# First-iteration schedule moved: value projection to slot 1, input transposes, routing logits, projection tiles, root and sigmoids to later slots, Pool normalisation interleaved with masking

A Trainium2 kernel in raw Bass, reviewed for correctness before it was run.

## The reference

~~~python
import numpy as np
import jax
import jax.numpy as jnp
def _softmax(x, axis=-1):
    return jax.nn.softmax(x, axis=axis)
def _gelu(x):
    return jax.nn.gelu(x, approximate=True)
def _silu(x):
    return jax.nn.silu(x)
def _sigmoid(x):
    return jax.nn.sigmoid(x)
def _layernorm(x, axis=-1, eps=1e-05):
    m = jnp.mean(x, axis=axis, keepdims=True)
    v = jnp.var(x, axis=axis, keepdims=True)
    return (x - m) / jnp.sqrt(v + eps)
def _scatter_add(tgt, idx, src, axis=0):
    return tgt.at[idx].add(src)
def _segment_sum(src, seg, n):
    return jax.ops.segment_sum(src, seg, n)
kernel_name = 'mk_prb_d1_jaxref_r8_b3f696'
def setup_inputs(seed: int=0):
    np.random.seed(seed)
    _w = jnp.asarray
    def _L0_attn_setup():
        import jax, jax.numpy as jnp
        import numpy as np
        B, S, DM = (2, 256, 128)
        H, F = (16, 16)
        DH = DM // H
        EPS = 1e-09
        X_NORM = float(np.sqrt(np.sqrt(F)))
        X2_NORM = float(np.sqrt(F))
        def feature_map(x):
            x2 = (x[..., :, None] * x[..., None, :]).reshape(*x.shape[:-1], F * F)
            x2 = x2 / jnp.sqrt(jnp.asarray(2.0, x.dtype))
            ones = jnp.ones_like(x[..., :1])
            return jnp.concatenate([ones, x / X_NORM, x2 / X2_NORM], axis=-1)
        key = jax.random.key(seed)
        k0, k1, k2, k3, k4 = jax.random.split(key, 5)
        hidden_states = jax.random.normal(k0, (B, S, DM), dtype=jnp.float32)
        scale = 1.0 / np.sqrt(DM)
        Wq = jax.random.normal(k1, (DM, H * F), dtype=jnp.float32) * scale
        Wk = jax.random.normal(k2, (DM, H * F), dtype=jnp.float32) * scale
        Wv = jax.random.normal(k3, (DM, H * DH), dtype=jnp.float32) * scale
        Wo = jax.random.normal(k4, (H * DH, DM), dtype=jnp.float32) * scale
        return {'hidden_states': hidden_states, 'Wq': Wq, 'Wk': Wk, 'Wv': Wv, 'Wo': Wo}
    _L0_attn_in = _L0_attn_setup()
    def _L0_ffn_setup():
        import jax, jax.numpy as jnp
        import numpy as np
        H = 128
        I = 64
        E = 8
        K = 2
        SI = I * 2
        B, S = (2, 128)
        def _mlp(x, gw, uw, dw):
            return jax.nn.silu(x @ gw.T) * (x @ uw.T) @ dw.T
        key = jax.random.key(seed)
        ks = jax.random.split(key, 9)
        s = 0.02
        return {'x': jax.random.normal(ks[0], (B, S, H), jnp.float32), 'gate_w': jax.random.normal(ks[1], (E, H), jnp.float32) * s, 'lb_bias': jnp.zeros((E,), jnp.float32), 'expert_gate_w': jax.random.normal(ks[2], (E, I, H), jnp.float32) * s, 'expert_up_w': jax.random.normal(ks[3], (E, I, H), jnp.float32) * s, 'expert_down_w': jax.random.normal(ks[4], (E, H, I), jnp.float32) * s, 'shared_gate_w': jax.random.normal(ks[5], (SI, H), jnp.float32) * s, 'shared_up_w': jax.random.normal(ks[6], (SI, H), jnp.float32) * s, 'shared_down_w': jax.random.normal(ks[7], (H, SI), jnp.float32) * s}
    _L0_ffn_in = _L0_ffn_setup()
    _d = {'L0_attn_hidden_states': _L0_attn_in['hidden_states'], 'L0_attn_Wq': _L0_attn_in['Wq'], 'L0_attn_Wk': _L0_attn_in['Wk'], 'L0_attn_Wv': _L0_attn_in['Wv'], 'L0_attn_Wo': _L0_attn_in['Wo'], 'L0_ffn_gate_w': _L0_ffn_in['gate_w'], 'L0_ffn_lb_bias': _L0_ffn_in['lb_bias'], 'L0_ffn_expert_gate_w': _L0_ffn_in['expert_gate_w'], 'L0_ffn_expert_up_w': _L0_ffn_in['expert_up_w'], 'L0_ffn_expert_down_w': _L0_ffn_in['expert_down_w'], 'L0_ffn_shared_gate_w': _L0_ffn_in['shared_gate_w'], 'L0_ffn_shared_up_w': _L0_ffn_in['shared_up_w'], 'L0_ffn_shared_down_w': _L0_ffn_in['shared_down_w']}
    _x0 = _d['L0_attn_hidden_states']
    _d['L0_attn_hidden_states'] = jax.random.normal(jax.random.fold_in(jax.random.key(seed), 1), (16, 512, 128), dtype=_x0.dtype)
    del _x0
    return _d
def reference(L0_attn_hidden_states, L0_attn_Wq, L0_attn_Wk, L0_attn_Wv, L0_attn_Wo, L0_ffn_gate_w, L0_ffn_lb_bias, L0_ffn_expert_gate_w, L0_ffn_expert_up_w, L0_ffn_expert_down_w, L0_ffn_shared_gate_w, L0_ffn_shared_up_w, L0_ffn_shared_down_w):
    def _L0_attn_ref(hidden_states, Wq, Wk, Wv, Wo):
        import jax, jax.numpy as jnp
        import numpy as np
        B, S, DM = (2, 256, 128)
        H, F = (16, 16)
        DH = DM // H
        EPS = 1e-09
        X_NORM = float(np.sqrt(np.sqrt(F)))
        X2_NORM = float(np.sqrt(F))
        def feature_map(x):
            x2 = (x[..., :, None] * x[..., None, :]).reshape(*x.shape[:-1], F * F)
            x2 = x2 / jnp.sqrt(jnp.asarray(2.0, x.dtype))
            ones = jnp.ones_like(x[..., :1])
            return jnp.concatenate([ones, x / X_NORM, x2 / X2_NORM], axis=-1)
        b, s, _ = hidden_states.shape
        q = (hidden_states @ Wq).reshape(b, s, H, F).transpose(0, 2, 1, 3)
        k = (hidden_states @ Wk).reshape(b, s, H, F).transpose(0, 2, 1, 3)
        v = (hidden_states @ Wv).reshape(b, s, H, DH).transpose(0, 2, 1, 3)
        q = feature_map(q)
        k = feature_map(k)
        qk = jnp.einsum('bhsd,bhtd->bhst', q, k)
        qk = jnp.tril(qk)
        qkv = jnp.einsum('bhst,bhtv->bhsv', qk, v)
        denom = jnp.einsum('bhsd,bhsd->bhs', q, jnp.cumsum(k, axis=2))
        out = qkv / (denom[..., None] + EPS)
        out = out.transpose(0, 2, 1, 3).reshape(b, s, H * DH)
        return out @ Wo
    def _L0_ffn_ref(x, gate_w, lb_bias, expert_gate_w, expert_up_w, expert_down_w, shared_gate_w, shared_up_w, shared_down_w):
        import jax, jax.numpy as jnp
        import numpy as np
        H = 128
        I = 64
        E = 8
        K = 2
        SI = I * 2
        B, S = (2, 128)
        def _mlp(x, gw, uw, dw):
            return jax.nn.silu(x @ gw.T) * (x @ uw.T) @ dw.T
        b, s, h = x.shape
        xf = x.reshape(-1, h)
        logits = xf @ gate_w.T + lb_bias
        scores = jax.nn.sigmoid(logits.astype(jnp.float32))
        topw, topi = jax.lax.top_k(scores, K)
        topw = (topw / (topw.sum(-1, keepdims=True) + 1e-08)).astype(x.dtype)
        out = jnp.zeros_like(xf)
        for e in range(E):
            m = topi == e
            sel = m.any(axis=-1)
            cnt = m.sum()
            wmean = (topw * m).sum() / jnp.maximum(cnt, 1).astype(topw.dtype)
            y = _mlp(xf, expert_gate_w[e], expert_up_w[e], expert_down_w[e])
            out = out + jnp.where(sel[:, None], y * wmean, jnp.zeros((), x.dtype))
        out = out.reshape(b, s, h)
        out = out + _mlp(x, shared_gate_w, shared_up_w, shared_down_w)
        return out
    x = L0_attn_hidden_states
    xn = _layernorm(x, axis=-1)
    x = x + _L0_attn_ref(xn, L0_attn_Wq, L0_attn_Wk, L0_attn_Wv, L0_attn_Wo) + _L0_ffn_ref(xn, L0_ffn_gate_w, L0_ffn_lb_bias, L0_ffn_expert_gate_w, L0_ffn_expert_up_w, L0_ffn_expert_down_w, L0_ffn_shared_gate_w, L0_ffn_shared_up_w, L0_ffn_shared_down_w)
    return x
_drawn_inputs = setup_inputs
def setup_inputs(seed=0):
    import zlib
    import numpy as np
    out = dict(_drawn_inputs(seed))
    spreads = {'L0_ffn_lb_bias': (0.0, 0.8)}
    factors = {'L0_ffn_gate_w': 8.0,
     'L0_ffn_expert_gate_w': 8.0,
     'L0_ffn_expert_up_w': 8.0,
     'L0_ffn_expert_down_w': 8.0,
     'L0_ffn_shared_gate_w': 8.0,
     'L0_ffn_shared_up_w': 8.0,
     'L0_ffn_shared_down_w': 8.0}
    for name, (base, spread) in spreads.items():
        noise = np.random.default_rng([zlib.crc32(name.encode()), seed]).standard_normal(out[name].shape)
        drawn = base * np.exp(spread * noise) if base else spread * noise
        out[name] = jnp.asarray(drawn.astype(out[name].dtype))
    for name, factor in factors.items():
        out[name] = (out[name] * factor).astype(out[name].dtype)
    return out
~~~

## The kernel before

This version passed the check below.

Parts that the change does not touch are left out, as marked.

~~~python
import concourse.bass as bass
from concourse import mybir
from contextlib import ExitStack
NB, S, D = 16, 512, 128
H, F, DV = 16, 16, 8
E, I = 8, 64
P = 128
NC = S // P
NT = NB * NC
GROUP = 4
NG = H // GROUP
UNITS = GROUP + 1
SLOTS = NG * UNITS
OCT = 8
NOCT = H // OCT
TILES = E * I // P + 1
HID = TILES * P
PARTS = 3
Q_SLOTS = (0, 1, 2, 0, 1, 0)
K_SLOTS = (0, 0, 0, 1, 1, 2)
KROWS = F * len(Q_SLOTS)
VW = 32
LN_EPS, TOP_EPS, ATT_EPS = 1e-5, 1e-8, 1e-9
MASKS = 2 * GROUP + 1
PAIRS, QUADS, HALVES = NB // 2, NB // 4, 2
X_GROUPS = ((0, 1), (1, 4), (4, PAIRS))
PAIR_SLOT = (None, 0, 1, 2, 8, 9, 10, 11)
LOGIT_SLOT = (1, 3, 10, 12)
V_SLOT, PROJECT_SLOTS = 5, (6, 7, 13, 14)
ROOT_SLOT = 5
SEL_SLOT = 1
SIGMOID_SLOT = (8, 14)
POOL_CHUNKS = (1, 1, 1)
WQ, WK, WV = 0, H * F, 2 * H * F
GATE = WV + H * DV
UP = GATE + HID
WCOLS = UP + HID
def moe_attention_program(nc, x, w_in, w_v, w_o, w_down, w_route, route_bias, out):
    fp32, bf16, fp32r, i32 = mybir.dt.float32, mybir.dt.bfloat16, mybir.dt.float32r, mybir.dt.int32
    ALU, ACT, AX = mybir.AluOpType, mybir.ActivationFunctionType, mybir.AxisListType
    ctx = ExitStack()
    with ctx:
        def sb(name, shape, dt=fp32):
            return ctx.enter_context(nc.sbuf_tensor(name, shape, dt))
        def sem(name):
            return ctx.enter_context(nc.semaphore(name))
        def scratch(name, shape, dt=fp32):
            return nc.dram_tensor(name, shape, dt, kind="Internal").ap()
        sums_d = scratch("sums", [DV + 1, H, S])
        recip_d = scratch("recip", [H, S])
        sel_d = scratch("choices", [NB, E, S], bf16)
        xnT = sb("xnT", [P, NB * S])
        wts = sb("wts", [P, 2, UNITS, 1024])
        q_st = sb("q_stack", [KROWS, NOCT, OCT, S], bf16)
        k_st = sb("k_stack", [KROWS, NOCT, OCT, S], bf16)
        qk_parts = sb("qk_parts", [P, 2 * NOCT, PARTS, S], bf16)
        rest = sb("rest", [P, 2, S])
        w_hi, w_lo = sb("w_hi", [P, WCOLS], fp32r), sb("w_lo", [P, WCOLS], fp32r)
        wv_s, wo_s = sb("wv", [P, H * DV]), sb("wo", [P, D])
        wd_s = sb("wd", [P, TILES, D])
        wr_s, bias_s = sb("wr", [P, VW]), sb("route_bias_s", [P, E])
        xa_hi, xa_lo = sb("xa_hi", [P, S], fp32r), sb("xa_lo", [P, S], fp32r)
        xb_hi, xb_lo = sb("xb_hi", [P, S], fp32r), sb("xb_lo", [P, S], fp32r)
        xv = sb("xv", [P, S])
        vp = sb("v_padded", [P, NC, H, VW])
        raw = sb("raw_sums", [P, NG, S])
        w_raw = raw[:].rearrange("p g s -> p (g s)")[:, 0:WCOLS]
        num, rec, cum, att = sb("num", [P, S]), sb("rec", [P, S]), sb("cum", [P, S]), sb("att", [P, S])
        den, denr, count = sb("den", [P, S // OCT]), sb("denr", [P, S // OCT]), sb("count", [P, S // OCT])
        count_i = sb("count_i", [P, S // OCT], i32)
        ones = sb("ones", [P, S])
        sil = sb("sil", [P, 2, S])
        hid = sb("hid", [P, TILES, S])
        xres, y = sb("xres", [P, NC, D]), sb("y", [P, NC, D])
        ident = sb("ident", [P, P])
        sel = sb("sel", [P, NB, E, NC])
        selT = sb("selT", [P, QUADS, P], bf16)
        chosen = sb("chosen", [P, TILES - 1, S], bf16)
        logit = sb("logit", [P, NT, E])
# ... lines 80 to 87 left out
        ps_s = ctx.enter_context(nc.psum_tensor("ps_s", [P, 2, 1024], fp32))
        ps_av = ctx.enter_context(nc.psum_tensor("ps_av", [P, S], fp32))
        ps_x = [ctx.enter_context(nc.psum_tensor(f"ps_x{n}", [P, S], fp32)) for n in range(3)]
        (B_VT, B_G0, B_U0, B_G1, B_V, B_U1, B_G2, B_U2, B_G3, B_U3, B_G4, B_U4,
         B_Q0, B_K0, B_Q1, B_K1, B_OUT) = (ps_x[n % 3] for n in range(1, 18))
        B_G, B_U, B_P = (B_G0, B_G1, B_G2, B_G3, B_G4), (B_U0, B_U1, B_U2, B_U3, B_U4), (B_Q0, B_K0, B_Q1, B_K1)
        x_in = [sem(f"x_in{g}") for g in range(len(X_GROUPS))]
        wp_in, wp_hi, wp_split, xn_pool_step, xn_pool = (sem(n) for n in (
            "wp_in", "wp_hi", "wp_split", "xn_pool_step", "xn_pool"))
# ... lines 97 to 100 left out
        biased = sem("biased")
        var_ready, sqrt_ready, xnT_ready, logits_ps, logits_ready = (sem(n) for n in (
            "var_ready", "sqrt_ready", "xnT_ready", "logits_ps", "logits_ready"))
        scores_e, route_step, per_e_ready, wmean_ps, wd_ready = (sem(n) for n in (
            "scores_e", "route_step", "per_e_ready", "wmean_ps", "wd_ready"))
# ... lines 106 to 117 left out
        gate_ps, up_ps, silu_ready, hid_ready = sem("gate_ps"), sem("up_ps"), sem("silu_ready"), sem("hid_ready")
        v_ps, vp_ready = sem("v_ps"), sem("vp_ready")
        qk_ps, part0_ready, rest_ready, part1_ready, part2_ready = (sem(n) for n in (
            "qk_ps", "part0_ready", "rest_ready", "part1_ready", "part2_ready"))
# ... lines 122 to 126 left out
        STACK_DMAS = 2 * len(Q_SLOTS)
# ... lines 128 to 130 left out
        def batch_cols(b):
            return bass.ds(b * S, S) if not isinstance(b, int) else slice(b * S, b * S + S)
        def tile_bank(b, t):
            if isinstance(b, int) and b == 0:
                return ps_s[:, t // 2, (t % 2) * S:(t % 2 + 1) * S]
            return B_P[t][:]
        def group_of(k):
            return next(g for g, (k0, k1) in enumerate(X_GROUPS) if k0 <= k < k1)
        def normalised(b, by_pool):
            counts = [POOL_CHUNKS[group_of(a // 2)] for a in range(b + 1)]
            return sum(n if by_pool else NC - n for n in counts)
        def rows_of(t, b):
            return t[bass.ds(b, 1)].rearrange("a (c p) d -> p (a c) d", p=P)
        @block.sync
        def _(sp):
            for g, (k0, k1) in enumerate(X_GROUPS):
                sp.dma_start(xnT[:, 2 * k0 * S:2 * k1 * S].rearrange("p (k d) -> p k d", d=D),
                             x[2 * k0:2 * k1].rearrange("b (c p) d -> p (b c) d", p=P)).then_inc(x_in[g], 16)
# ... lines 149 to 154 left out
            def stacks(b, o):
                if not isinstance(b, int) or b > 0:
                    sp.wait_ge(scores_ready, (b - 1) * SLOTS + 2 * UNITS * (o + 1))
                    sp.sem_inc(turns, 1)
# ... lines 159 to 171 left out
            def iteration(i, attend, experts, project):
# ... lines 173 to 175 left out
                if experts:
                    if not isinstance(f, int) or f > 0:
                        sp.wait_ge(y_ready, f)
                        sp.sem_inc(turns, 1)
# ... lines 180 to 190 left out
                    sp.dma_start(den[:], sums_d[DV].rearrange("h (k s) -> (h k) s", s=S // OCT)).then_inc(den_in, 16)
                    if not isinstance(f, int) or f > 0:
                        sp.wait_ge(num_sum, f)
                    sp.dma_start(num[:], sums_d[0:DV].rearrange("d h s -> h d s")).then_inc(num_in, 16)
                    sp.wait_ge(recip_ready, f + 1)
                    sp.dma_start(recip_d.rearrange("h (k s) -> (h k) s", s=S // OCT), denr[:]).then_inc(recip_out, 16)
                    sp.wait_ge(recip_out, f * 16 + 16)
                    if not isinstance(f, int) or f > 0:
                        sp.wait_ge(att_ready, f)
                    sp.dma_start(rec[:], recip_d.unsqueeze(1).to_broadcast([H, DV, S])).then_inc(rec_in, 16)
# ... lines 201 to 219 left out
        def _(pool):
# ... lines 221 to 225 left out
            nc.gpsimd.memset(wr_s[:, E:VW], 0.0).then_inc(const_step, 1)
            nc.gpsimd.memset(ident[:], 0.0).then_inc(const_step, 1)
            nc.gpsimd.memset(vp[:], 0.0).then_inc(const_step, 1)
            nc.gpsimd.memset(ones[:], 1.0).then_inc(const_step, 1)
            pool.wait_ge(const_step, 4)
            nc.gpsimd.affine_select(out=ident[:], in_=ident[:], compare_op=ALU.not_equal, fill=1.0, base=0,
                                    pattern=[[-1, P]], channel_multiplier=1).then_inc(consts, 1)
            nc.gpsimd.memset(vp[:, :, :, DV:DV + 1], 1.0).then_inc(consts, 1)
            nc.gpsimd.iota(order[:], pattern=[[-1, E]], base=E, channel_multiplier=0,
                           allow_small_or_imprecise_dtypes=True).then_inc(consts, 1)
            nc.gpsimd.iota(count_i[:], pattern=[[1, S // OCT]], base=0, channel_multiplier=S // OCT).then_inc(consts, 1)
            def mask(b, u):
                g, j = divmod(u, UNITS)
                w = wts[:, g % 2, j, :]
                pool.wait_ge(squares_ready, b * SLOTS + u + 1)
                pool.sem_inc(turns, 1)
                keep = dict(compare_op=ALU.is_ge, fill=0.0, base=0, channel_multiplier=-1)
                if j < GROUP:
                    v = w.rearrange("p (a n) -> p a n", a=2)[:, :, 0:P]
                    nc.gpsimd.affine_select(out=v, in_=v, pattern=[[0, 2], [1, P]], **keep).then_inc(masked, 1)
                    v = w[:, 1024 - P:1024]
                    nc.gpsimd.affine_select(out=v, in_=v, pattern=[[1, P]], **keep).then_inc(masked, 1)
                else:
                    v = w.rearrange("p (a n) -> p a n", a=GROUP)[:, :, 0:P]
                    nc.gpsimd.affine_select(out=v, in_=v, pattern=[[0, GROUP], [1, P]], **keep).then_inc(masked, 1)
            def normalise(k):
                pool.wait_ge(rstd_ready, group_of(k) + 1)
                if k >= 2:
                    pool.wait_ge(xt_ready, 2 * (k - 1))
                for b in (2 * k, 2 * k + 1):
                    for c in range(NC - POOL_CHUNKS[group_of(k)], NC):
                        row = b * NC + c
                        to = xn[b % 4][:, c, :]
                        step(nc.gpsimd.tensor_tensor(to, xnT[:, row * D:row * D + D],
                                                     mean[:, row:row + 1].to_broadcast([P, D]), ALU.subtract), xn_pool_step)
                        nc.gpsimd.tensor_tensor(to, to, rstd[:, row:row + 1].to_broadcast([P, D]),
                                                ALU.mult).then_inc(xn_pool, 1)
            normalise(0)
            pool.wait_ge(w_in_sem, 16 * 6)
            cols = slice(GATE, WCOLS)
            nc.gpsimd.tensor_copy(w_hi[:, cols], w_raw[:, cols]).then_inc(w_split_hi, 1)
            pool.wait_ge(w_split_hi, 1)
            nc.gpsimd.tensor_tensor(w_lo[:, cols], w_raw[:, cols], w_hi[:, cols].bitcast(fp32),
                                    ALU.subtract).then_inc(w_split, 1)
            def iteration(i):
                for u in range(SLOTS):
                    mask(i, u)
            for k in range(*X_GROUPS[1]):
                normalise(k)
            for u in range(SLOTS):
                mask(0, u)
                for k in range(*X_GROUPS[2]):
                    if PAIR_SLOT[k] == u + 2:
                        normalise(k)
            with pool.Fori(1, NB) as i:
                iteration(i)
        @block.scalar
        def _(act):
            def root(g):
                rows = slice(2 * NC * X_GROUPS[g][0], 2 * NC * X_GROUPS[g][1])
                act.wait_ge(var_ready, g + 1)
                nc.scalar.activation(tmp[:, rows], var[:, rows], ACT.Sqrt).then_inc(sqrt_ready, 1)
            def transposed(k):
                for b in (2 * k, 2 * k + 1):
                    act.wait_ge(xt_ready, b + 1)
                    nc.scalar.activation(xnT[:, batch_cols(b)], ps_x[b % 2][:], ACT.Copy).then_inc(xnT_ready, 1)
            def quad_out(q):
                act.wait_ge(quad_ps, q + 1)
                nc.scalar.activation(quad_logits, ps_x[2][:], ACT.Copy).then_inc(quad_ready, 1)
            def logits_out(q):
                act.wait_ge(logits_ps, q + 1)
                nc.scalar.activation(
                    logit[:, 4 * q * NC:4 * (q + 1) * NC, :].rearrange("p (b c) e -> p c b e", c=NC),
                    ps_x[2][:].rearrange("p (c b w) -> p c b w", b=4, w=VW)[:, :, :, 0:E], ACT.Copy).then_inc(logits_ready, 1)
            def sigmoids(h):
                rows = slice(h * NT // HALVES, (h + 1) * NT // HALVES)
                act.wait_ge(biased, h + 1)
                nc.scalar.activation(score[:, rows, :], logit[:, rows, :], ACT.Sigmoid).then_inc(scores_e, 1)
            def square(b, u):
                g, j = divmod(u, UNITS)
                act.wait_ge(scores_ready, b * SLOTS + u + 1)
                if j == 0 and not (isinstance(b, int) and b == 0 and g < 2):
                    act.wait_ge(av_ready, b * NG + g - 1)
                nc.scalar.activation(wts[:, g % 2, j, :], ps_s[:, u % 2, :], ACT.Square, bias=1.0,
                                     scale=0.25).then_inc(squares_ready, 1)
            def sums_out_of_psum(b, g):
                act.wait_ge(av_ready, b * NG + g + 1)
                if g == 0 and not (isinstance(b, int) and b == 0):
                    act.wait_ge(sums_out, b * (16 * GROUP))
                nc.scalar.activation(raw[:, g, :], ps_av[:], ACT.Copy).then_inc(raw_ready, 1)
            def silu(b, j):
                act.wait_ge(gate_ps, b * TILES + j + 1)
                if j >= 2:
                    act.wait_ge(hid_ready, b * TILES + j - 1)
                elif not (isinstance(b, int) and b == 0):
                    act.wait_ge(hid_ready, b * TILES)
                elif j == 0:
                    act.wait_ge(table_ready, 1)
                nc.scalar.activation(sil[:, j % 2, :], B_G[j][:], ACT.Silu).then_inc(silu_ready, 1)
            def part0(b, t):
                act.wait_ge(qk_ps, b * 4 + t + 1)
                if not (isinstance(b, int) and b == 0):
                    act.wait_ge(stack_in[t // 2], b * (16 * STACK_DMAS))
                nc.scalar.activation(qk_parts[:, t, 0, :], tile_bank(b, t), ACT.Copy).then_inc(part0_ready, 1)
            def v_out(b):
                act.wait_ge(v_ps, b + 1)
                if not (isinstance(b, int) and b == 0):
                    act.wait_ge(av_ready, b * NG)
                else:
                    act.wait_ge(consts, 4)
                nc.scalar.activation(vp[:].rearrange("p c h w -> p (c h) w")[:, :, 0:DV],
                                     B_V[:].rearrange("p (k d) -> p k d", d=DV), ACT.Copy).then_inc(vp_ready, 1)
            def iteration(i, attend, experts, project):
                f, n = i - 1, i + 1
                first, final = (isinstance(i, int) and i == k for k in (0, NB))
                if final:
                    sums_out_of_psum(f, NG - 1)
                project_slots = PROJECT_SLOTS if first else (11, 12, 13, 14)
                for u in range(SLOTS):
                    if attend:
                        square(i, u)
                    if first:
                        for q, slot in enumerate(LOGIT_SLOT):
                            if u == slot:
                                quad_out(q)
                            if u == slot + 1:
                                logits_out(q)
                        if u in PAIR_SLOT:
                            transposed(PAIR_SLOT.index(u))
                        if u in SIGMOID_SLOT:
                            sigmoids(SIGMOID_SLOT.index(u))
                    if u == SEL_SLOT and isinstance(i, int) and i == 1:
                        act.wait_ge(selT_ps, 1)
                        nc.scalar.activation(selT[:].rearrange("p q n -> p (q n)"), ps_x[0][:],
                                             ACT.Copy).then_inc(selT_ready, 1)
                    if experts and u in (1, 3, 5, 7, 9):
                        silu(f, (u - 1) // 2)
                    if u == 4 and experts and not final:
                        sums_out_of_psum(f, NG - 1)
                    if u == (V_SLOT if first else 4) and attend:
                        v_out(i)
                    if first and u == ROOT_SLOT:
                        root(2)
                    if attend and u in (9, 14, 19):
                        if first and u == 9:
                            act.wait_ge(w_split, 1)
                        sums_out_of_psum(i, u // UNITS - 1)
# ... lines 373 to 388 left out
        def _(dve):
# ... lines 390 to 402 left out
            def mean_and_rstd(g):
                r = slice(2 * NC * X_GROUPS[g][0], 2 * NC * X_GROUPS[g][1])
                dve.wait_ge(stats_step, r.stop)
                nc.vector.tensor_tensor(m1[:, r], stat[:, r, 1], stat[:, r, 4], ALU.subtract).then_inc(rstd_step, 1)
# ... lines 407 to 411 left out
                step(nc.vector.scalar_tensor_tensor(var[:, r], m2[:, r], 1.0 / D, m1[:, r], ALU.mult, ALU.add), rstd_step)
                nc.vector.tensor_scalar(var[:, r], var[:, r], LN_EPS, None, ALU.add).then_inc(var_ready, 1)
                step(nc.vector.tensor_scalar(mean[:, r], mean[:, r], 0.5, None, ALU.mult), rstd_step)
                dve.wait_ge(sqrt_ready, g + 1)
                step(nc.vector.reciprocal(rstd[:, r], tmp[:, r]), rstd_step)
# ... lines 417 to 420 left out
                dve.wait_ge(rstd_ready, g + 1)
            def normalise(k):
                if k >= 2:
                    dve.wait_ge(xt_ready, 2 * (k - 1))
# ... lines 425 to 429 left out
            def split_x(b, hi, lo, hi_sem, lo_sem):
                nc.vector.tensor_scalar(hi[:], xnT[:, batch_cols(b)], 1.0, None, ALU.mult).then_inc(hi_sem, 1)
                dve.wait_ge(hi_sem, b + 1)
                nc.vector.tensor_tensor(lo[:], xnT[:, batch_cols(b)], hi[:].bitcast(fp32),
                                        ALU.subtract).then_inc(lo_sem, 1)
            def split_tile(b, t):
                r = rest[:, t % 2, :]
                dve.wait_ge(part0_ready, b * 4 + t + 1)
                if t >= 2:
                    dve.wait_ge(part2_ready, b * 4 + t - 1)
                elif not (isinstance(b, int) and b == 0):
                    dve.wait_ge(part2_ready, b * 4 + t - 1)
                nc.vector.tensor_tensor(r, tile_bank(b, t), qk_parts[:, t, 0, :], ALU.subtract).then_inc(rest_ready, 1)
# ... lines 443 to 447 left out
            def hidden(b, j):
                dve.wait_ge(up_ps, b * TILES + j + 1)
                dve.wait_ge(silu_ready, b * TILES + j + 1)
                if j == 0 and not (isinstance(b, int) and b == 0):
                    dve.wait_ge(out_ps, b)
                nc.vector.tensor_tensor(hid[:, j, :], B_U[j][:], sil[:, j % 2, :], ALU.mult).then_inc(hid_ready, 1)
# ... lines 454 to 458 left out
            def copy_xv(b):
                if not isinstance(b, int) or b > 0:
                    dve.wait_ge(v_ps, b)
                nc.vector.tensor_scalar(xv[:], xnT[:, batch_cols(b)], 1.0, None, ALU.mult).then_inc(xv_ready, 1)
            def add_route_bias(h):
                dve.wait_ge(logits_ready, (h + 1) * QUADS // HALVES)
                rows = slice(h * NT // HALVES, (h + 1) * NT // HALVES)
                nc.vector.tensor_tensor(logit[:, rows, :], logit[:, rows, :],
                                        bias_s[:].unsqueeze(1).to_broadcast([P, NT // HALVES, E]),
                                        ALU.add).then_inc(biased, 1)
            def routing(h):
# ... lines 470 to 488 left out
                nc.vector.tensor_scalar(
                    sel[:, h * NB // HALVES:(h + 1) * NB // HALVES].rearrange("p b e c -> p b c e"),
                    r.rearrange("p (b c) e -> p b c e", c=NC), 1.0, None, ALU.mult).then_inc(sel_ready, 1)
            def route_weights(h):
                rows = slice(h * NT // HALVES, (h + 1) * NT // HALVES)
# ... lines 494 to 507 left out
            def mean_weights():
                dve.wait_ge(wmean_ps, 1)
                nc.vector.tensor_copy(wmean[:], B_Q1[:, 0:2 * E].rearrange("p (a e) -> p a e", a=2)).then_inc(wmean_copied, 1)
                dve.wait_ge(wmean_copied, 1)
                step(nc.vector.tensor_scalar(wmean[:, 1, :], wmean[:, 1, :], 1.0, None, ALU.max), route_step)
                step(nc.vector.reciprocal(wmean[:, 1, :], wmean[:, 1, :]), route_step)
                step(nc.vector.tensor_tensor(wmean[:, 0, :], wmean[:, 0, :], wmean[:, 1, :], ALU.mult), route_step)
            def weigh_down():
                dve.wait_ge(w_in_sem, 16 * 6)
                for e in range(E):
                    r = slice(I * (e % 2), I * (e % 2) + I)
                    nc.vector.tensor_scalar(wd_s[r, e // 2, :], wd_s[r, e // 2, :], wmean[r, 0, e:e + 1], None,
                                            ALU.mult).then_inc(wd_ready, 1)
            def token_counts():
                dve.wait_ge(consts, 4)
                step(nc.vector.tensor_single_scalar(count_i[:], count_i[:], S - 1, ALU.bitwise_and), route_step)
                step(nc.vector.tensor_copy(count[:], count_i[:]), route_step)
                step(nc.vector.tensor_scalar(count[:], count[:], 1.0, None, ALU.add), route_step)
            def prepare_group(g):
                dve.wait_ge(x_in[g], 16)
                for k in range(*X_GROUPS[g]):
                    statistics(k)
                if g == 2:
                    add_route_bias(0)
                mean_and_rstd(g)
                for k in range(*X_GROUPS[g]):
                    normalise(k)
                    if g == 2 and k - X_GROUPS[2][0] < 2:
                        split_tile(1, k - X_GROUPS[2][0])
            def iteration(i, attend, experts, project):
                f, n = i - 1, i + 1
# ... lines 539 to 542 left out
                if experts:
# ... lines 544 to 551 left out
                    dve.wait_ge(den_in, f * 16 + 16)
                    if not isinstance(f, int) or f > 0:
                        dve.wait_ge(recip_out, f * 16)
                    nc.vector.scalar_tensor_tensor(den[:], den[:], 2 * ATT_EPS, count[:], ALU.add,
# ... lines 556 to 560 left out
                if attend:
                    if experts:
                        dve.wait_ge(up_ps, f * TILES + TILES)
                    split_x(i, xa_hi, xa_lo, xa_hi_ready, xa_ready)
                if not experts:
                    prepare_group(2)
                    routing(0)
# ... lines 568 to 578 left out
                if experts:
# ... lines 580 to 583 left out
                    dve.wait_ge(rec_in, f * 16 + 16)
                    if not isinstance(f, int) or f > 0:
                        dve.wait_ge(out_ps, f)
                    nc.vector.tensor_tensor(att[:], cum[:], rec[:], ALU.mult).then_inc(att_ready, 1)
# ... lines 588 to 592 left out
                if experts:
                    dve.wait_ge(out_ps, f + 1)
                    dve.wait_ge(xres_in, f * 16 + 16)
                    if not isinstance(f, int) or f > 0:
                        dve.wait_ge(y_out, f * 16)
                    nc.vector.tensor_tensor(y[:], B_OUT[:].rearrange("p (c d) -> p c d", d=D), xres[:],
# ... lines 599 to 601 left out
            mean_and_rstd(0)
            normalise(0)
            dve.wait_ge(wp_in, 16)
            split_weights(slice(0, GATE), wp_hi, wp_split)
# ... lines 606 to 619 left out
        def _(pe):
# ... lines 621 to 630 left out
            def routing_logits(q):
                pe.wait_ge(xnT_ready, 4 * q + 4)
                if q == 0:
                    pe.wait_ge(w_in_sem, 16 * 6)
                else:
                    pe.wait_ge(logits_ready, q)
                for j in range(4):
                    last = nc.tensor.matmul(ps_x[2][32 * j:32 * j + VW, :], wr_s[:], xnT[:, batch_cols(4 * q + j)],
# ... lines 639 to 653 left out
            def scores(b, u):
                g, j = divmod(u, UNITS)
                o = g // 2
                if not (isinstance(b, int) and b == 0 and u < 2):
                    pe.wait_ge(squares_ready, b * SLOTS + u - 1)
                if u % (2 * UNITS) == 0:
# ... lines 660 to 665 left out
                if j < GROUP:
                    chunk(g * GROUP + j, 0, ps[:, 0:512])
                    chunk(g * GROUP + j, 1, ps[:, 512:896])
                    last = chunk(g * GROUP + j, 3, ps[:, 896:1024])
                else:
                    for jj in range(GROUP):
                        last = chunk(g * GROUP + jj, 2, ps[:, jj * 256:(jj + 1) * 256])
                last.then_inc(scores_ready, 1)
            AV = ((0, 0, 512), (1, 512, 896), (3, 896, 1024), (2, None, None))
            def weighted(b, g, n):
                key, lo, hi = AV[n]
                if n == 0:
                    pe.wait_ge(masked, b * (NG * MASKS) + (g + 1) * MASKS)
                    if not (isinstance(b, int) and b == 0 and g == 0):
                        pe.wait_ge(raw_ready, b * NG + g)
                    if g == 0:
                        pe.wait_ge(vp_ready, b + 1)
                for j in range(GROUP):
                    w = wts[:, g % 2, j, lo:hi] if key != 2 else wts[:, g % 2, GROUP, j * 256:(j + 1) * 256]
                    last = nc.tensor.matmul(ps_av[32 * j:32 * j + VW, key * P:S], vp[:, key, g * GROUP + j, :], w,
                                            start=(n == 0), stop=(n == 3))
# ... lines 687 to 691 left out
                three(B_U[j][:], UP + j * P, xa_hi, xa_lo).then_inc(up_ps, 1)
            def down_chunk(b, c):
                tok = slice(c * P, (c + 1) * P)
                for j in range(TILES):
                    nc.tensor.matmul(B_OUT[:, tok], hid[:, j, tok], wd_s[:, j, :], start=(c == 0 and j == 0),
                                     stop=False, skip_group_check=True)
            def attention_out(b):
                pe.wait_ge(att_ready, b + 1)
                for c in range(NC):
                    tok = slice(c * P, (c + 1) * P)
                    last = nc.tensor.matmul(B_OUT[:, tok], att[:, tok], wo_s[:], start=False, stop=(c == NC - 1),
                                            skip_group_check=True)
                last.then_inc(out_ps, 1)
            def iteration(i, attend, experts, project):
                f, n = i - 1, i + 1
                first, second, final = (isinstance(i, int) and i == k for k in (0, 1, NB))
                project_slots = PROJECT_SLOTS if first else (11, 12, 13, 14)
                if final:
                    for j in range(GROUP):
                        weighted(f, NG - 1, j)
                for u in range(SLOTS):
                    g, j = divmod(u, UNITS)
                    if attend:
                        scores(i, u)
                    if experts:
                        if u == 0:
                            pe.wait_ge(xa_ready, f + 1)
                            if not final:
                                pe.wait_ge(rest_ready, i * 4 + 4)
                            three(B_VT[:], WV, xa_hi, xa_lo).then_inc(vt_ps, 1)
                        if u == 1:
                            pe.wait_ge(y_ready, f)
                            gate(f, 0)
                        if u == 2:
                            if final:
                                pe.wait_ge(hid_ready, f * TILES)
                            else:
                                pe.wait_ge(rest_ready, i * 4 + 3)
                            if second:
                                pe.wait_ge(selT_ready, 1)
                            up(f, 0)
                        if u == 3:
                            pe.wait_ge(cum_ready, f + 1)
                            gate(f, 1)
                    if first:
                        for q, slot in enumerate(LOGIT_SLOT):
                            if u == slot:
                                if q == 2:
                                    pe.wait_ge(rest_ready, 4 + 2)
                                routing_logits(q)
                            if u == slot + 1:
                                transpose_logits(q)
                        if u in PAIR_SLOT:
                            if PAIR_SLOT.index(u) == X_GROUPS[2][0]:
                                pe.wait_ge(rest_ready, 4 + 1)
                            transpose_pair(PAIR_SLOT.index(u))
                    if u == (V_SLOT if first else 4) and attend:
                        if first:
                            pe.wait_ge(logits_ready, 2)
                        else:
                            pe.wait_ge(silu_ready, f * TILES + 1)
                        pe.wait_ge(xv_ready, i + 1)
                        for c in range(NC):
                            last = nc.tensor.matmul(B_V[:, c * P:(c + 1) * P], xv[:, c * P:(c + 1) * P], wv_s[:],
                                                    start=True, stop=True)
                        last.then_inc(v_ps, 1)
                    if experts:
                        if u == 5:
                            pe.wait_ge(hid_ready, f * TILES + 1)
                            up(f, 1)
                            pe.wait_ge(silu_ready, f * TILES + 2)
                            gate(f, 2)
                        if u == 6:
                            if attend:
                                pe.wait_ge(vp_ready, i + 1)
                            else:
                                pe.wait_ge(silu_ready, f * TILES + 1)
                            up(f, 2)
                        if u == 7:
                            pe.wait_ge(hid_ready, f * TILES + 2)
                            gate(f, 3)
                        if u == 8:
                            pe.wait_ge(silu_ready, f * TILES + 3)
                            up(f, 3)
                        if u == 9:
                            pe.wait_ge(hid_ready, f * TILES + 3)
                            gate(f, 4)
                        if u == 10:
                            pe.wait_ge(silu_ready, f * TILES + 4)
                            up(f, 4)
                    if project and u in project_slots:
                        t = project_slots.index(u)
                        if t == 1 and second:
                            pe.wait_ge(per_e_ready, HALVES)
                            pe.wait_ge(hid_ready, TILES)
                            for h in range(HALVES):
                                last = nc.tensor.matmul(B_Q1[:, 0:2 * E], ones[:, 0:P],
                                                        per_e[:, h].rearrange("p a e -> p (a e)"),
                                                        start=(h == 0), stop=(h == HALVES - 1))
                            last.then_inc(wmean_ps, 1)
                        if t == 0:
                            pe.wait_ge(xb_ready, n + 1)
                            if experts:
                                pe.wait_ge(hid_ready, f * TILES + 4)
                            else:
                                pe.wait_ge(xnT_ready, 2 * X_GROUPS[1][1])
                        if t == 1:
                            if experts:
                                pe.wait_ge(silu_ready, f * TILES + 5)
                            else:
                                pe.wait_ge(vp_ready, 1)
                        if t == 2:
                            if experts:
                                pe.wait_ge(hid_ready, f * TILES + 5)
                                if second:
                                    pe.wait_ge(wmean_copied, 1)
                            else:
                                pe.wait_ge(xnT_ready, NB)
                        if t == 3:
                            pe.wait_ge(rest_ready, n * 4 + 1)
                        project_tile(n, t)
                    if experts and u >= 15 and u < 15 + NC:
                        if u == 15:
                            if project:
                                pe.wait_ge(rest_ready, n * 4 + 2)
                            if second:
                                pe.wait_ge(wd_ready, E)
                            pe.wait_ge(hid_ready, f * TILES + TILES)
                            pe.wait_ge(hid_masked, f * (TILES - 1) + TILES - 1)
                        down_chunk(f, u - 15)
                    if j > 0:
                        if g == 0 and experts and not final:
                            weighted(f, NG - 1, j - 1)
                        elif g > 0 and attend:
                            weighted(i, g - 1, j - 1)
                    if second and u == SEL_SLOT:
                        pe.wait_ge(sel_ready, HALVES)
                        pe.wait_ge(rest_ready, i * 4 + 3)
                        for q in range(QUADS):
                            last = nc.tensor.transpose(
                                ps_x[0][:, q * P:(q + 1) * P],
                                sel[:, 4 * q:4 * q + 4].rearrange("p b e c -> p (b e c)"), ident[:])
                        last.then_inc(selT_ps, 1)
                    if experts and u == SLOTS - 1:
                        attention_out(f)
            transpose_pair(0)
            pe.wait_ge(wp_split, 1)
            pe.wait_ge(xb_ready, 1)
            for t in range(4):
                project_tile(0, t)
            pe.wait_ge(rest_ready, 4)
            iteration(0, True, False, True)
            iteration(1, True, True, True)
            with pe.Fori(2, NB - 1) as i:
                iteration(i, True, True, True)
            iteration(NB - 1, True, True, False)
            iteration(NB, False, True, False)
def _layouts(v):
# ... lines 850 to 866 left out
def kernel(**inputs):
# ... lines 868 to 873 left out
    for name, a in _layouts(inputs).items():
        a = _np.ascontiguousarray(a)
        arrays[f"in_{name}"] = a
        args.append(nc.dram_tensor(f"in_{name}", a.shape, _mybir.dt.from_np(a.dtype), kind="ExternalInput").ap())
    out = nc.dram_tensor("out", (NB, S, D), _mybir.dt.float32, kind="ExternalOutput").ap()
# ... lines 879 to 882 left out
~~~

## The change

The change starts batch 0's score and mask pipeline sooner by taking the normalisation of pairs 1 to 3 out of Pool's path before the first masks and placing each pair two slots ahead of its transpose. The value projection moves to slot 1, so `vp` is ready early. Transposes, routing logits, projection tiles, the square root of the third input group and the sigmoids move to later slots. The waits on the shared PSUM bank `ps_x[2]` are re-pointed to match the new order: V first, then logits, then tile 1 of the next projection.

~~~diff
--- before.py
+++ after.py
@@ -23,14 +23,14 @@
 LN_EPS, TOP_EPS, ATT_EPS = 1e-5, 1e-8, 1e-9
 MASKS = 2 * GROUP + 1
 PAIRS, QUADS, HALVES = NB // 2, NB // 4, 2
 X_GROUPS = ((0, 1), (1, 4), (4, PAIRS))
-PAIR_SLOT = (None, 0, 1, 2, 8, 9, 10, 11)
-LOGIT_SLOT = (1, 3, 10, 12)
-V_SLOT, PROJECT_SLOTS = 5, (6, 7, 13, 14)
-ROOT_SLOT = 5
+PAIR_SLOT = (None, 4, 5, 6, 9, 10, 11, 12)
+LOGIT_SLOT = (5, 7, 11, 13)
+V_SLOT, PROJECT_SLOTS = 1, (7, 8, 14, 15)
+ROOT_SLOT = 7
 SEL_SLOT = 1
-SIGMOID_SLOT = (8, 14)
+SIGMOID_SLOT = (9, 15)
 POOL_CHUNKS = (1, 1, 1)
 WQ, WK, WV = 0, H * F, 2 * H * F
 GATE = WV + H * DV
 UP = GATE + HID
@@ -269,13 +269,11 @@
                                     ALU.subtract).then_inc(w_split, 1)
             def iteration(i):
                 for u in range(SLOTS):
                     mask(i, u)
-            for k in range(*X_GROUPS[1]):
-                normalise(k)
             for u in range(SLOTS):
                 mask(0, u)
-                for k in range(*X_GROUPS[2]):
+                for k in range(1, PAIRS):
                     if PAIR_SLOT[k] == u + 2:
                         normalise(k)
             with pool.Fori(1, NB) as i:
                 iteration(i)
@@ -735,8 +733,10 @@
                             gate(f, 1)
                     if first:
                         for q, slot in enumerate(LOGIT_SLOT):
                             if u == slot:
+                                if q == 0:
+                                    pe.wait_ge(vp_ready, 1)
                                 if q == 2:
                                     pe.wait_ge(rest_ready, 4 + 2)
                                 routing_logits(q)
                             if u == slot + 1:
@@ -745,11 +745,9 @@
                             if PAIR_SLOT.index(u) == X_GROUPS[2][0]:
                                 pe.wait_ge(rest_ready, 4 + 1)
                             transpose_pair(PAIR_SLOT.index(u))
                     if u == (V_SLOT if first else 4) and attend:
-                        if first:
-                            pe.wait_ge(logits_ready, 2)
-                        else:
+                        if not first:
                             pe.wait_ge(silu_ready, f * TILES + 1)
                         pe.wait_ge(xv_ready, i + 1)
                         for c in range(NC):
                             last = nc.tensor.matmul(B_V[:, c * P:(c + 1) * P], xv[:, c * P:(c + 1) * P], wv_s[:],
@@ -798,9 +796,9 @@
                         if t == 1:
                             if experts:
                                 pe.wait_ge(silu_ready, f * TILES + 5)
                             else:
-                                pe.wait_ge(vp_ready, 1)
+                                pe.wait_ge(logits_ready, 2)
                         if t == 2:
                             if experts:
                                 pe.wait_ge(hid_ready, f * TILES + 5)
                                 if second:
~~~

## The check

The check is the build for the chip, then a run in the instruction-level simulator with its race detector on. The run must end, and the outputs must be finite and agree with the reference within bounds. The ways it can end:

A. it passes
B. a data race: two accesses to the same memory (SBUF, PSUM or DRAM) that nothing orders, a PSUM bank conflict among them
C. a semaphore race: a wait that different increments can meet, or an increment or clear that is not ordered with a wait and can change what the wait sees
D. deadlock or hang: instructions wait on each other for ever, whether the build finds the cycle, the simulator stops, or the run times out
E. NaN or inf turns up in an output or on the way
F. wrong values: finite, but they differ from the reference by more than the check allows
G. a read of memory that was never written or still holds another tile's data, or an access out of bounds
H. the build refuses the kernel: no space, an operand or instruction that the hardware rules do not allow, or a check of the builder such as low-precision accumulation
I. the chip stops the program with an error

## The review, before the run

**Engine order around the third input group (least trusted).** The architecture page of the Trainium skill says each engine runs its own instruction stream and meets the others only through semaphores. A wait placed early in one stream therefore holds back everything behind it. The moved slots have to respect ScalarE's order against VectorE's.

VectorE, in `iteration(0)`, runs `prepare_group(2)`. After the statistics it calls `add_route_bias(0)`, and only then `mean_and_rstd(2)`. The bias begins with `dve.wait_ge(logits_ready, (h + 1) * QUADS // HALVES)`, which is 1 * 4 // 2 = 2. The only visible increment of `var_ready` is one per call of `mean_and_rstd`. Its third increment therefore comes after `logits_ready` has reached 2.

ScalarE raises `logits_ready` once per `logits_out(q)`, at `u == slot + 1`. With `LOGIT_SLOT = (5, 7, 11, 13)`, `logits_out(0)` runs at u=6 and `logits_out(1)` at u=8. `ROOT_SLOT = 7` puts `root(2)` at u=7, and `root(2)` starts with `act.wait_ge(var_ready, g + 1)`, that is 3.

The wait cycle:
- ScalarE at u=7 has finished `square(0, 7)` and `quad_out(1)` and waits in `root(2)` for `var_ready` 3.
- VectorE waits in `add_route_bias(0)` for `logits_ready` 2, with `logits_ready` at 1, and cannot reach the write of `var`.
- `logits_out(1)`, which would give 2, is at u=8 of the stream that ScalarE is blocked in.

TensorE cannot break the cycle. It can complete `transpose_logits(1)` at u=8, but ScalarE must do the evacuation. TensorE then stops too, at the new `pe.wait_ge(logits_ready, 2)` before projection tile 1, if not earlier.

In the old schedule `logits_out(1)` was at u=4 and `root(2)` at u=5, so the order was right. The change does not touch `prepare_group`.

**V bank.** `B_V` is `ps_x[2]`, the logits bank. V at u=1 has no earlier visible user of it. `routing_logits(0)` at u=5 now waits `vp_ready` 1, which follows ScalarE's read in `v_out(0)`. Safe.

**Projection banks.** Tile 0 goes to `ps_x[1]` at u=7 and waits `xnT_ready` 8, so pairs 0 to 3 have been copied out. Tile 1 goes to `ps_x[2]` at u=8 behind `logits_ready` 2. The bank order is safe; it is only never reached.

**Transposes and logits.** Pair 1 at u=4 precedes logits 0 at u=5 (needs 4 batches), and pairs 1, 2 and 3 at u=4, 5 and 6 precede logits 1 at u=7 (needs 8). Pairs 4 and 5 at u=9 and 10 precede logits 2 at u=11. These counts are consistent.

**Pool.** `normalise(1)`, `(2)` and `(3)` follow masks 2, 3 and 4. `normalise(3)` needs `xt_ready` 4, from pair 1 at u=4. `weighted(0, 0, 0)` at u=6 needs 9 masks, which units 0 to 4 supply (4 * 2 + 1). No cycle here.

**xv.** V at u=1 needs `xv_ready` 1. The call of `copy_xv(0)` is not shown. If it came behind `normalise(3)` on VectorE, that would be a second cycle, since pair 1 is transposed only at u=4. It would also be a hang.

**Races, numerics, build.** The `xn[b % 4]` reuse keeps its `xt_ready` wait, and `raw` still waits for `w_split` at u=9. No operand, shape, dtype or formula changes. No earlier unordered access is visible before u=7.

A repair would put `ROOT_SLOT` after `logits_out(1)`, at u=8 or later and still ahead of the pair-4 work, or move `add_route_bias(0)` behind `mean_and_rstd(2)` with the ScalarE order rechecked.

Chances: A 3%, B 3%, C 1%, D 90%, E 0.5%, F 1%, G 0.5%, H 0.5%, I 0.5%.

Forecast: D

## The result

The version deadlocked.

~~~text
DeadlockException: Deadlock detected!
simulate(): machine quiescent with 44 timeline(s) still parked — deadlock:
  core 0 I-111: parked on SemWait { wait: SyncWait { sync_type: semaphore, id: 135, ant_name: Some("scores_ready"), wait_mode: sem_ge_imm, wait_value: Some(10), wait_reg: None }, receive_overhead_ns: 0 }
  core 0 I-1364: parked on SemWait { wait: SyncWait { sync_type: semaphore, id: 122, ant_name: Some("logits_ready"), wait_mode: sem_ge_imm, wait_value: Some(2), wait_reg: None }, receive_overhead_ns: 7 }
  core 0 I-1366: parked on DeviceAcquire { device: Engine { engine: DVE, component: WAIT_STAGE }, role: OTHER, parts: DeviceParts { mask: 65535, mode: 0 } }
  core 0 I-1367: parked on DeviceAcquire { device: Engine { engine: DVE, component: WAIT_STAGE }, role: OTHER, parts: DeviceParts { mask: 65535, mode: 0 } }
  core 0 I-1368: parked on DeviceAcquire { device: Engine { engine: DVE, component: WAIT_STAGE }, role: OTHER, parts: DeviceParts { mask: 65535, mode: 0 } }
  core 0 I-1370: parked on DeviceAcquire { device: Engine { engine: DVE, component: WAIT_STAGE }, role: OTHER, parts: DeviceParts { mask: 65535, mode: 0 } }
  core 0 I-1372: parked on DeviceAcquire { device: Engine { engine: DVE, component: WAIT_STAGE }, role: OTHER, parts: DeviceParts { mask: 65535, mode: 0 } }
  core 0 I-1374: parked on DeviceAcquire { device: Engine { engine: DVE, component: WAIT_STAGE }, role: OTHER, parts: DeviceParts { mask: 65535, mode: 0 } }
  core 0 I-1375: parked on DeviceAcquire { device: Engine { engine: DVE, component: WAIT_STAGE }, role: OTHER, parts: DeviceParts { mask: 65535, mode: 0 } }
  core 0 I-1377: parked on DeviceAcquire { device: Engine { engine: DVE, component: WAIT_STAGE }, role: OTHER, parts: DeviceParts { mask: 65535, mode: 0 } }
  core 0 I-2006: parked on DeviceAcquire { device: Engine { engine: PE, component: WAIT_STAGE }, role: OTHER, parts: DeviceParts { mask: 65535, mode: 0 } }
  core 0 I-2006: parked on SemWait { wait: SyncWait { sync_type: semaphore, id: 122, ant_name: Some("logits_ready"), wait_mode: sem_ge_imm, wait_value: Some(2), wait_reg: None }, receive_overhead_ns: 29 }
  core 0 I-2007: parked on DeviceAcquire { device: Engine { engine: PE, component: WAIT_STAGE }, role: OTHER, parts: DeviceParts { mask: 65535, mode: 0 } }
  core 0 I-2008: parked on DeviceAcquire { device: Engine { engine: PE, component: WAIT_STAGE }, role: OTHER, parts: DeviceParts { mask: 65535, mode: 0 } }
  core 0 I-2009: parked on DeviceAcquire { device: Engine { engine: PE, component: WAIT_STAGE }, role: OTHER, parts: DeviceParts { mask: 65535, mode: 0 } }
[cut]
~~~

## The repair

A later version passed the same check. Against the failing version:

~~~diff
--- before.py
+++ after.py
@@ -18,22 +18,22 @@
 PARTS = 3
 Q_SLOTS = (0, 1, 2, 0, 1, 0)
 K_SLOTS = (0, 0, 0, 1, 1, 2)
 KROWS = F * len(Q_SLOTS)
 VW = 32
 LN_EPS, TOP_EPS, ATT_EPS = 1e-5, 1e-8, 1e-9
 MASKS = 2 * GROUP + 1
 PAIRS, QUADS, HALVES = NB // 2, NB // 4, 2
 X_GROUPS = ((0, 1), (1, 4), (4, PAIRS))
-PAIR_SLOT = (None, 4, 5, 6, 9, 10, 11, 12)
-LOGIT_SLOT = (5, 7, 11, 13)
+PAIR_SLOT = (None, 3, 4, 5, 9, 10, 11, 12)
+LOGIT_SLOT = (4, 6, 11, 13)
 V_SLOT, PROJECT_SLOTS = 1, (7, 8, 14, 15)
-ROOT_SLOT = 7
+ROOT_SLOT = 8
 SEL_SLOT = 1
 SIGMOID_SLOT = (9, 15)
 POOL_CHUNKS = (1, 1, 1)
 WQ, WK, WV = 0, H * F, 2 * H * F
 GATE = WV + H * DV
 UP = GATE + HID
 WCOLS = UP + HID
 def moe_attention_program(nc, x, w_in, w_v, w_o, w_down, w_route, route_bias, out):
     fp32, bf16, fp32r, i32 = mybir.dt.float32, mybir.dt.bfloat16, mybir.dt.float32r, mybir.dt.int32
~~~

## Why

**The fault.** Two lines disagree about order. `ROOT_SLOT = 7` fixes when ScalarE runs `root(2)`. `LOGIT_SLOT = (5, 7, 11, 13)` fixes when ScalarE runs `logits_out(1)`, which is at `slot + 1`, u=8. VectorE's order in `prepare_group(2)` needs the opposite: `add_route_bias(0)` stands before `mean_and_rstd(2)`.

**Code order on each engine, first iteration.**
- ScalarE: `logits_out(0)` at u=6 brings `logits_ready` to 1. At u=7 come `square(0, 7)`, `quad_out(1)` and then `root(2)`. `logits_out(1)`, the second increment, is at u=8, behind `root(2)`.
- VectorE: `add_route_bias(0)` waits for `(h + 1) * QUADS // HALVES` = 1 * 4 // 2 = 2. Behind it, `mean_and_rstd(2)` makes the third increment of `var_ready`.

**The cycle.** `root(2)` begins with `act.wait_ge(var_ready, g + 1)`, so it waits for 3. That increment is behind VectorE's wait for `logits_ready` 2. The increment to 2 is behind `root(2)`. Neither engine can move.

**The message.** I-1364 is parked on `logits_ready` with value 2. The instructions after it are parked on the `WAIT_STAGE` of DVE, which fits `add_route_bias(0)`.

I-2006 on PE waits for the same value. That fits the new `pe.wait_ge(logits_ready, 2)` before projection tile 1 at u=8. The other PE wait for 2 in the code shown, in `routing_logits(2)`, is at u=11 and so comes later.

PE has then issued the scores of u=0 to u=8, so `scores_ready` can reach at most 9. I-111 waits for 10, which fits the SP wait of `stacks` for b=1, o=0: 0 * 20 + 2 * 5 * 1. PE and SP are victims; neither holds anything that the two blocked engines need.

In the version before, `logits_out(1)` ran at u=4 and `root(2)` at u=5, so the order was right.

**The repair.** `ROOT_SLOT = 8` moves `root(2)` one slot later. `LOGIT_SLOT = (4, 6, 11, 13)` moves `logits_out(1)` to u=7. ScalarE now raises `logits_ready` to 2 before it waits for `var_ready` 3. VectorE can add the bias and write the variance, and `root(2)` is released. This is a cure: the inverted order is gone, and no wait has been dropped or weakened.

`PAIR_SLOT` has no part in the cycle itself; it supports the earlier logits. `routing_logits(1)` needs `xnT_ready` 8, which includes pair 3. With logits 1 at u=6 and pair 3 still at u=6, PE would wait before its own `transpose_pair(3)`, because the logits come first inside a slot. Pair 3 at u=5 avoids that. Likewise pair 1 at u=3 serves logits 0 at u=4.

By code order, `ROOT_SLOT = 8` alone would also break the cycle. At u=8 the loop with `logits_out(1)` stands above `if first and u == ROOT_SLOT`. That smaller repair is not run.

**Not settled.** The tool output is cut before any ScalarE entry appears, so ScalarE's wait in `root(2)` is read from the code. The repair was run as a whole, so no run separates its three lines.

## On a chip

It would hang on a chip as well: the cycle lies in the program's own semaphore waits, and the Trainium skill's page "Debugging Trainium Hangs" names an unsatisfiable set of semaphore waits as a cause of kernel hangs. No chip run is shown.

## The review in hindsight

The review named the fault and chose the right letter. The deciding step was to place both sides of `logits_ready` in engine order: VectorE's wait for 2 stands before the write of `var`, and `logits_out(1)` at u=8 stands after `root(2)` at u=7. It also saw that TensorE would stop at the new wait before tile 1, which the message bears out.

Its first proposed repair, the root at u=8 or later and ahead of the pair-4 work, covers the value 8 that the later version uses; that version also moved the logits and the pairs. The second, moving `add_route_bias(0)` behind `mean_and_rstd(2)`, is not run.

Its spare suspicion, a second cycle through `xv_ready` with V at u=1, was stated as conditional on a call that is not visible. The repaired version keeps `V_SLOT` at 1 and passes, so that suspicion is closed.

## What to carry to other kernels

When work is moved between slots of a hand-synchronised schedule, list for each engine the waits and increments in their new order, and compare them with the unmoved order on the engines they meet. Look for an engine that waits early for a result whose producer first needs a later increment from that same engine. An offset such as `slot + 1` counts: the increment that matters may come one slot after the constant that appears to set it. The order of statements inside one slot counts too.
